# A change to a kernel

A Trainium2 kernel in Tile for eight cores. Each change is traced through the code before it is run; then its result is given, and at the end why.

## The inputs

From the reference program:

~~~python
kernel_name = 'mk_flamingo_gated_d2_seqx_r4_5016f5'
~~~

The reference program's inputs, by name, type and shape, before any split over the cores:

~~~text
x: bfloat16 [8, 256, 512]
ctx_2048: bfloat16 [8, 256, 512]
g_xattn: bfloat16 [2]
g_ffn: bfloat16 [2]
L0_xattn_Wh: bfloat16 [4, 128, 128]
L0_xattn_wg_w: bfloat16 [512, 512]
L0_xattn_wo_w: bfloat16 [512, 512]
L0_xattn_gn_gamma: bfloat16 [512]
L0_xattn_gn_beta: bfloat16 [512]
L0_ffn_W_up: bfloat16 [512, 512]
L0_ffn_W_down: bfloat16 [512, 512]
L0_ffn_W_gate: bfloat16 [8, 512]
L0_ffn_W_expert: bfloat16 [512, 512]
L1_ffn_w_gate: bfloat16 [512, 64]
L1_ffn_w_shared_up: bfloat16 [512, 256]
L1_ffn_w_shared_down: bfloat16 [128, 512]
L1_ffn_w_up: bfloat16 [64, 512, 128]
L1_ffn_w_down: bfloat16 [64, 64, 512]
~~~

## The kernel

This version passes the check below.

~~~python
from contextlib import ExitStack
import ml_dtypes
import numpy as np
import concourse.bass as bass
from concourse import mybir
BF = mybir.dt.bfloat16
HF = mybir.dt.float16
F32 = mybir.dt.float32
ALU = mybir.AluOpType
ACT = mybir.ActivationFunctionType
AX = mybir.AxisListType
NC8 = [list(range(8))]
D = 512
NE = 64
NPAIR = 33
NTANH = 3
GUARD_ENGINES = (mybir.EngineType.PE, mybir.EngineType.Activation, mybir.EngineType.DVE)
SC = float(1.0 / np.sqrt(32.0))
def input_shard_spec():
    return {"x": (None, ("core_a", "core_b", "hbm"), None)}
def _tables():
    S, H = 256, 4
    gam = 1.0 - 2.0 ** (-5.0 - np.arange(H, dtype=np.float64))
    idx = np.arange(S, dtype=np.float64)
    expo = idx[None, :] - idx[:, None]
    Dm = np.where(expo[None] <= 0, gam[:, None, None] ** expo[None], 0.0)
    Dn = Dm / np.sqrt(Dm.sum(-1))[:, None, :]
    Dn = Dn / np.sqrt(128.0)
    dn = np.zeros((8, 128, 256), np.float32)
    for c in range(8):
        dn[c] = Dn[:, 32 * c : 32 * c + 32, :].reshape(128, 256)
    pre = np.zeros((8, 4, 2, 8, 256), np.float32)
    b = np.arange(8)
    for c in range(8):
        for half in range(2):
            bp = 4 * half + np.arange(4)
            for R in range(8):
                m = (bp[:, None] < b[None, :]) | ((bp[:, None] == b[None, :]) & (R < c))
                pre[c, :, half, R, :] = np.repeat(m.astype(np.float32), 32, axis=1)
    p = np.arange(128)
    tri = ((p[:, None] < p[None, :]) & (p[:, None] // 32 == p[None, :] // 32)).astype(np.float32)
    bind = (p[:, None] // 32 == np.arange(4)[None, :]).astype(np.float32)
    return dn, pre, tri, bind
def kernel(tc, ins, outs):
    nc = tc.nc
    V, S, G, PE, SY = nc.vector, nc.scalar, nc.gpsimd, nc.tensor, nc.sync
    dn, pre, tri, bind = _tables()
    bf = ml_dtypes.bfloat16
    dn_d = nc.inline_tensor(dn, name="dn_tab")
    pre_d = nc.inline_tensor(pre.astype(bf), name="pre_tab")
    cst_d = nc.inline_tensor(np.concatenate([np.eye(128, dtype=np.float32), tri, bind], axis=1).astype(bf), name="cst_tab")
    idh_d = nc.inline_tensor(np.eye(128, dtype=np.float16), name="idh_tab")
    pid = nc.sync.partition_id()
    S.preload_act_table_set("natural_log_exp_and_others")
    with ExitStack() as st:
        pool = st.enter_context(tc.sbuf_pool(name="sb", bufs=1))
        work = st.enter_context(tc.sbuf_pool(name="wk", bufs=2))
        ps = st.enter_context(tc.psum_pool(name="ps", bufs=4))
        psu = st.enter_context(tc.psum_pool(name="psu", bufs=2))
        acc = st.enter_context(tc.psum_pool(name="acc", bufs=1))
        dram = st.enter_context(tc.tile_pool(name="dr", bufs=1, space=bass.MemoryType.DRAM))
        stA = st.enter_context(ExitStack())
        pa_ = stA.enter_context(tc.sbuf_pool(name="sba", bufs=1))
        def bank(dt=F32, n=512, name="bk"):
            return ps.tile([128, n], dt, name=name, tag="bk")
        def evac2(out, in_, n):
            V.tensor_copy(out[:, 0 : n // 2], in_[:, 0 : n // 2])
            S.copy(out[:, n // 2 : n], in_[:, n // 2 : n])
        warm = pa_.tile([128, D], BF, name="warm")
        V.memset(warm[:], 0.0)
        def warm_up(n):
            pw_ = bank(name="pwarm")
            for _ in range(n):
                PE.matmul(out=pw_[:], lhsT=warm[:, 0:128], rhs=warm[:], start=True, stop=True)
        cst = pool.tile([128, 260], BF, name="cst")
        idh = pool.tile([128, 128], HF, name="idh")
        xb = pa_.tile([128, 2, D], BF, name="xb")
        ctx = pa_.tile([128, 16, D], BF, name="ctx")
        wh = pa_.tile([128, 4, 128], BF, name="wh")
        wg = pa_.tile([128, 4, D], BF, name="wg")
        wo = pa_.tile([128, 4, D], BF, name="wo")
        wup = pa_.tile([128, 4, D], BF, name="wup")
        wdn = pa_.tile([128, 4, D], BF, name="wdn")
        wex = pa_.tile([128, 4, D], BF, name="wex")
        wgt = pa_.tile([8, D], BF, name="wgt")
        cown = pool.tile([128, 2, D], BF, name="cown")
        dnm = pa_.tile([128, 256], F32, name="dnm")
        prem = pool.tile([4, 2, 8, 256], BF, name="prem")
        gam = pa_.tile([128, D], BF, name="gam")
        bet = pa_.tile([128, D], BF, name="bet")
        gates = pool.tile([128, 4], BF, name="gates")
        wgate1 = pool.tile([128, 4, NE], BF, name="wgate1")
        wsu = pool.tile([128, 4, 256], BF, name="wsu")
        wup1 = pool.tile([128, NE, 4, 128], BF, name="wup1")
        def ktile(w):
            return w[:, :].rearrange("(k p) d -> p k d", p=128)
        def bcast(v, n):
            return v[:].rearrange("(o n) -> o n", o=1).to_broadcast([128, n])
        SY.dma_start(out=xb[:], in_=ins["x"][:, :, :].rearrange("b j d -> (b j) d").rearrange("(t p) d -> p t d", p=128))
        SY.dma_start(out=idh[:], in_=idh_d[:, :])
        SY.dma_start(out=cst[:], in_=cst_d[:, :])
        SY.dma_start(out=wh[:], in_=ins["L0_xattn_Wh"][:, :, :].rearrange("h d e -> d h e"))
        cf = ins["ctx_2048"][:, :, :].rearrange("b s d -> (b s) d").rearrange("(q p) d -> p q d", p=128)
        for i in range(4):
            SY.dma_start(out=ctx[:, 4 * i : 4 * i + 4, :], in_=cf[:, 4 * i : 4 * i + 4, :])
        SY.dma_start(out=dnm[:], in_=dn_d[bass.ds(pid, 1), :, :].rearrange("o p t -> (o p) t"))
        SY.dma_start(out=wg[:], in_=ktile(ins["L0_xattn_wg_w"]))
        SY.dma_start(out=gam[:], in_=bcast(ins["L0_xattn_gn_gamma"], D))
        SY.dma_start(out=bet[:], in_=bcast(ins["L0_xattn_gn_beta"], D))
        SY.dma_start(out=gates[:, 0:2], in_=bcast(ins["g_xattn"], 2))
        SY.dma_start(out=gates[:, 2:4], in_=bcast(ins["g_ffn"], 2))
        SY.dma_start(out=wo[:], in_=ktile(ins["L0_xattn_wo_w"]))
        SY.dma_start(out=wup[:], in_=ktile(ins["L0_ffn_W_up"]))
        SY.dma_start(out=wdn[:], in_=ktile(ins["L0_ffn_W_down"]))
        SY.dma_start(out=wex[:], in_=ktile(ins["L0_ffn_W_expert"]))
        SY.dma_start(out=wgt[:], in_=ins["L0_ffn_W_gate"][:, :])
        for T in range(2):
            SY.dma_start(out=cown[:, T, :], in_=ins["ctx_2048"][4 * T : 4 * T + 4, bass.ds(pid * 32, 32), :])
        SY.dma_start(out=wgate1[:], in_=ins["L1_ffn_w_gate"][:, :].rearrange("(p k) e -> p k e", k=4))
        SY.dma_start(out=prem[:], in_=pre_d[bass.ds(pid, 1), :, :, :, :].rearrange("o b h r t -> (o b) h r t"))
        SY.dma_start(out=wsu[:], in_=ins["L1_ffn_w_shared_up"][:, :].rearrange("(p k) e -> p k e", k=4))
        upv = ins["L1_ffn_w_up"][:, :, :].rearrange("e (p k) h -> p e k h", k=4)
        for i in range(8):
            SY.dma_start(out=wup1[:, 8 * i : 8 * i + 8, :, :], in_=upv[:, 8 * i : 8 * i + 8, :, :])
        ident = cst[:, 0:128]
        trim = cst[:, 128:256]
        bindm = cst[:, 256:260]
        nhalf = pool.tile([128, 2], F32, name="nhalf")
        G.memset(nhalf[:], -0.5)
        one4 = pool.tile([4, 1], BF, name="one4")
        G.memset(one4[:], 1.0)
        warm_up(9)
        epsl = pool.tile([128, 2], F32, name="epsl")
        G.memset(epsl[:, 0:1], 1e-5)
        G.memset(epsl[:, 1:2], 1e-3)
        tg = pool.tile([128, 4], F32, name="tg")
        V.tensor_scalar(out=tg[:], in0=gates[:], scalar1=2.0, scalar2=80.0, op0=ALU.mult, op1=ALU.min)
        S.activation(out=tg[:], in_=tg[:], func=ACT.Exp)
        V.tensor_scalar(out=tg[:], in0=tg[:], scalar1=1.0, scalar2=None, op0=ALU.add)
        V.reciprocal(out=tg[:], in_=tg[:])
        V.tensor_scalar(out=tg[:], in0=tg[:], scalar1=-2.0, scalar2=1.0, op0=ALU.mult, op1=ALU.add)
        def ln_stats(src, eps_col, name, pool_pow=False):
            st6 = work.tile([128, 6], F32, name=name + "s")
            mv = work.tile([128, 2], F32, name=name + "m")
            rs = work.tile([128, 1], F32, name=name + "r")
            V.bn_stats(out=st6[:], in_=src)
            V.bn_aggr(out=mv[:], in_=st6[:])
            if pool_pow:
                V.tensor_scalar(out=rs[:], in0=mv[:, 1:2], scalar1=epsl[:, eps_col : eps_col + 1], scalar2=None, op0=ALU.add)
                G.tensor_tensor(out=rs[:], in0=rs[:], in1=nhalf[:, 0:1], op=ALU.pow)
            else:
                S.activation(out=rs[:], in_=mv[:, 1:2], func=ACT.Ln, bias=epsl[:, eps_col : eps_col + 1])
                S.activation(out=rs[:], in_=rs[:], func=ACT.Exp, scale=-0.5)
            return mv, rs
        def layernorm(src, out, name, pool_pow=False):
            mv, rs = ln_stats(src, 0, name, pool_pow)
            V.tensor_scalar(out=out, in0=src, scalar1=mv[:, 0:1], scalar2=rs[:], op0=ALU.subtract, op1=ALU.mult)
        def transpose_tile(src, dst, strided=False, name="ptt"):
            pt = bank(HF, 1024, name)
            for k in range(4):
                a = src[:, k::4] if strided else src[:, k * 128 : (k + 1) * 128]
                PE.transpose(out=pt[:, k * 128 : k * 128 + 128], in_=a, identity=idh[:])
            evac2(dst.rearrange("p k t -> p (k t)"), pt, 512)
        xf = pa_.tile([128, 2, D], F32, name="xf")
        xT1 = pa_.tile([128, 2, 4, 128], HF, name="xT1")
        for T in range(2):
            xn1 = work.tile([128, D], HF, name="xn")
            layernorm(xb[:, T, :], xn1[:], "l1")
            transpose_tile(xn1, xT1[:, T])
        G.tensor_copy(xf[:], xb[:])
        pw = bank(BF, 1024, "pw")
        whT = pa_.tile([128, 4, 128], BF, name="whT")
        for h in range(4):
            PE.transpose(out=pw[:, h * 128 : h * 128 + 128], in_=wh[:, h, :], identity=ident)
        evac2(whT[:].rearrange("p h e -> p (h e)"), pw, 512)
        pm = bank()
        mh = pa_.tile([128, 4, 128], BF, name="mh")
        for h in range(4):
            PE.matmul(out=pm[:, h * 128 : h * 128 + 128], lhsT=whT[:, h, :], rhs=whT[:, h, :], start=True, stop=True)
        evac2(mh[:].rearrange("p h e -> p (h e)"), pm, 512)
        qT = pa_.tile([128, 4, 256], BF, name="qT")
        for T in range(2):
            pq = bank()
            for h in range(4):
                PE.matmul(out=pq[:, h * 128 : h * 128 + 128], lhsT=mh[:, h, :], rhs=xT1[:, T, h, :], start=True, stop=True)
            V.tensor_copy(qT[:, 0:2, T * 128 : T * 128 + 128], pq[:, 0:256].rearrange("p (h t) -> p h t", h=2))
            S.copy(qT[:, 2:4, T * 128 : T * 128 + 128], pq[:, 256:512].rearrange("p (h t) -> p h t", h=2))
        ctxT = pa_.tile([128, 4, 8, 256], BF, name="ctxT")
        psc = acc.tile([128, 256], F32, name="psc", tag="y0")
        def scores(b):
            for h in range(4):
                PE.matmul(
                    out=psc[32 * h : 32 * h + 32, :], lhsT=qT[:, h, b * 32 : b * 32 + 32], rhs=ctxT[:, h, b, :],
                    start=b == 0, stop=b == 7, tile_position=(0, 32 * h),
                )
        for b in range(8):
            pt = bank(BF, 1024, "ptc")
            for h in range(4):
                for th in range(2):
                    PE.transpose(
                        out=pt[:, h * 256 + th * 128 : h * 256 + th * 128 + 128],
                        in_=ctx[:, 2 * b + th, h * 128 : h * 128 + 128], identity=ident,
                    )
            V.tensor_copy(ctxT[:, 0:2, b, :], pt[:, 0:512].rearrange("p (h t) -> p h t", h=2))
            S.copy(ctxT[:, 2:4, b, :], pt[:, 512:1024].rearrange("p (h t) -> p h t", h=2))
            if b:
                scores(b - 1)
        scores(7)
        am = pa_.tile([128, 256], F32, name="am")
        am1 = pa_.tile([128, 256], F32, name="am1")
        ab = pa_.tile([128, 256], BF, name="ab")
        V.tensor_tensor(out=am[:], in0=psc[:], in1=dnm[:], op=ALU.mult)
        V.tensor_scalar(out=am1[:], in0=am[:], scalar1=1.0, scalar2=None, op0=ALU.max)
        V.scalar_tensor_tensor(out=ab[:], in0=am[:], scalar=-1.0, in1=am1[:], op0=ALU.mult, op1=ALU.max)
        Wg_ = pa_.tile([128, 2, D], HF, name="Wg_")
        Wb_ = pa_.tile([128, 2, D], HF, name="Wb_")
        for T in range(2):
            pg = bank()
            for k in range(4):
                PE.matmul(out=pg[:], lhsT=xT1[:, T, k, :], rhs=wg[:, k, :], start=k == 0, stop=k == 3)
            wr = work.tile([128, D], HF, name="wr")
            S.activation(out=wr[:], in_=pg[:], func=ACT.Relu)
            G.tensor_tensor(out=Wg_[:, T, :], in0=wr[:], in1=gam[:], op=ALU.mult)
            G.tensor_tensor(out=Wb_[:, T, :], in0=wr[:], in1=bet[:], op=ALU.mult)
        pa = bank(BF, 1024, "pa")
        for th in range(2):
            PE.transpose(out=pa[:, th * 128 : th * 128 + 128], in_=ab[:, th * 128 : th * 128 + 128], identity=ident)
        aT = pa_.tile([128, 2, 128], BF, name="aT")
        evac2(aT[:].rearrange("p a b -> p (a b)"), pa, 256)
        oT = pa_.tile([128, 2, 4, 128], BF, name="oT")
        for T in range(2):
            po = bank()
            for h in range(4):
                for b in range(4):
                    for th in range(2):
                        PE.matmul(
                            out=po[:, h * 128 + b * 32 : h * 128 + b * 32 + 32],
                            lhsT=ctx[:, 2 * (4 * T + b) + th, h * 128 : h * 128 + 128], rhs=aT[:, th, h * 32 : h * 32 + 32],
                            start=th == 0, stop=th == 1,
                        )
            evac2(oT[:, T].rearrange("p h t -> p (h t)"), po, 512)
        wupT = pa_.tile([128, 4, D], BF, name="wupT")
        wdnT = pa_.tile([128, 4, D], BF, name="wdnT")
        for src, dst in ((wup, wupT), (wdn, wdnT)):
            for kk in range(2):
                pt = bank(BF, 1024, "ptw")
                for k2 in range(2):
                    for o in range(4):
                        PE.transpose(
                            out=pt[:, k2 * 512 + o * 128 : k2 * 512 + o * 128 + 128],
                            in_=src[:, o, (2 * kk + k2) * 128 : (2 * kk + k2) * 128 + 128], identity=ident,
                        )
                evac2(dst[:, 2 * kk : 2 * kk + 2, :].rearrange("p k o -> p (k o)"), pt, 1024)
        wgtT = pa_.tile([128, 4, 8], BF, name="wgtT")
        pt = bank(BF, 1024, "ptg")
        for k in range(4):
            PE.transpose(out=pt[:, k * 8 : k * 8 + 8], in_=wgt[:, k * 128 : k * 128 + 128], identity=ident[0:8, 0:8])
        S.copy(wgtT[:].rearrange("p k e -> p (k e)"), pt[:, 0:32])
        v1 = pool.tile([128, 4, 8, 33], BF, name="v1")
        G.memset(v1[:, :, :, 32:33], 1.0)
        pt = bank(BF, 1024, "ptv")
        for k in range(4):
            for T in range(2):
                PE.transpose(out=pt[:, k * 256 + T * 128 : k * 256 + T * 128 + 128], in_=cown[:, T, k * 128 : k * 128 + 128], identity=ident)
        for k in range(4):
            S.copy(v1[:, k, :, 0:32], pt[:, k * 256 : k * 256 + 256].rearrange("p (g c) -> p g c", g=8))
        kmax = pool.tile([4, 2], F32, name="kmax")
        for T in range(2):
            sq = work.tile([128, D], BF, name="sq")
            G.tensor_tensor(out=sq[:], in0=cown[:, T, :], in1=cown[:, T, :], op=ALU.mult)
            pn = bank()
            PE.matmul(out=pn[0:4, :], lhsT=bindm, rhs=sq[:], start=True, stop=True)
            V.reduce_max(out=kmax[:, T : T + 1], in_=pn[0:4, :], axis=AX.X)
        wyT = pa_.tile([128, 2, 4, 128], HF, name="wyT")
        x1 = pa_.tile([128, 2, D], F32, name="x1")
        pOs = []
        for T in range(2):
            pO = bank()
            pOs.append(pO)
            for h in range(4):
                PE.matmul(out=pO[:, h * 128 : h * 128 + 128], lhsT=oT[:, T, h, :], rhs=wh[:, h, :], start=True, stop=True)
        wys = []
        for T in range(2):
            mvo, rso = ln_stats(pOs[T][:], 1, "lo")
            nmr = work.tile([128, 1], F32, name="nmr")
            V.scalar_tensor_tensor(out=nmr[:], in0=mvo[:, 0:1], scalar=-1.0, in1=rso[:], op0=ALU.mult, op1=ALU.mult)
            z = work.tile([128, D], HF, name="z")
            S.activation(out=z[:], in_=pOs[T][:], func=ACT.Identity, scale=rso[:], bias=nmr[:])
            wy = work.tile([128, D], HF, name="xn")
            V.tensor_tensor(out=z[:], in0=z[:], in1=Wg_[:, T, :], op=ALU.mult)
            V.tensor_tensor(out=wy[:], in0=z[:], in1=Wb_[:, T, :], op=ALU.add)
            wys.append(wy)
        for T in range(2):
            transpose_tile(wys[T], wyT[:, T])
        for T in range(2):
            p_ = bank()
            for k in range(4):
                PE.matmul(out=p_[:], lhsT=wyT[:, T, k, :], rhs=wo[:, k, :], start=k == 0, stop=k == 3)
            V.scalar_tensor_tensor(out=x1[:, T, :], in0=p_[:], scalar=tg[:, 0:1], in1=xf[:, T, :], op0=ALU.mult, op1=ALU.add)
        xT2 = pa_.tile([128, 2, 4, 128], HF, name="xT2")
        uT = pa_.tile([128, 2, 4, 128], HF, name="uT")
        x2 = pool.tile([128, 2, D], F32, name="x2")
        qb = pool.tile([128, 2, D], HF, name="qb")
        for T in range(2):
            xn2 = work.tile([128, D], HF, name="xn")
            layernorm(x1[:, T, :], xn2[:], "l2")
            transpose_tile(xn2, xT2[:, T])
        for T in range(2):
            pl = bank()
            for k in range(4):
                PE.matmul(out=pl[:, 0:8], lhsT=xT2[:, T, k, :], rhs=wgtT[:, k, :], start=k == 0, stop=k == 3)
            t8 = work.tile([128, 8], F32, name="t8")
            V.max(out=t8[:], in_=pl[:, 0:8])
            e2 = work.tile([128, 1], F32, name="e2")
            V.tensor_tensor(out=e2[:], in0=t8[:, 1:2], in1=t8[:, 0:1], op=ALU.subtract)
            S.activation(out=e2[:], in_=e2[:], func=ACT.Exp)
            r1 = work.tile([128, 1], F32, name="r1")
            V.tensor_scalar(out=r1[:], in0=e2[:], scalar1=1.0, scalar2=None, op0=ALU.add)
            V.reciprocal(out=r1[:], in_=r1[:])
            rw = work.tile([128, 1], F32, name="rw")
            V.scalar_tensor_tensor(out=rw[:], in0=e2[:], scalar=r1[:], in1=r1[:], op0=ALU.mult, op1=ALU.add)
            V.tensor_tensor(out=rw[:], in0=rw[:], in1=tg[:, 2:3], op=ALU.mult)
            pu = bank()
            for o in range(4):
                for k in range(4):
                    PE.matmul(out=pu[:, o * 128 : o * 128 + 128], lhsT=wupT[:, k, o * 128 : o * 128 + 128], rhs=xT2[:, T, k, :], start=k == 0, stop=k == 3)
            pe_ = bank()
            for k in range(4):
                PE.matmul(out=pe_[:], lhsT=xT2[:, T, k, :], rhs=wex[:, k, :], start=k == 0, stop=k == 3)
            ud = uT[:, T].rearrange("p k t -> p (k t)")
            V.tensor_scalar(out=ud[:, 0:256], in0=pu[:, 0:256], scalar1=0.0, scalar2=None, op0=ALU.max)
            S.activation(out=ud[:, 256:512], in_=pu[:, 256:512], func=ACT.Relu)
            V.scalar_tensor_tensor(out=x1[:, T, :], in0=pe_[:], scalar=rw[:], in1=x1[:, T, :], op0=ALU.mult, op1=ALU.add)
            pd = bank()
            for k in range(4):
                PE.matmul(out=pd[:], lhsT=uT[:, T, k, :], rhs=wdnT[:, k, :], start=k == 0, stop=k == 3)
            V.scalar_tensor_tensor(out=x2[:, T, :], in0=pd[:], scalar=tg[:, 2:3], in1=x1[:, T, :], op0=ALU.mult, op1=ALU.add)
            layernorm(x2[:, T, :], qb[:, T, :], "l3", pool_pow=T == 1)
        S.preload_act_table_set("exp_and_others")
        stA.close()
        pb_ = st.enter_context(tc.sbuf_pool(name="sbb", bufs=1, reuse_waits="tile"))
        wdn1 = pb_.tile([128, NPAIR, D], BF, name="wdn1")
        SY.dma_start(out=wdn1[:, 32, :], in_=ins["L1_ffn_w_shared_down"][:, :])
        dnv = ins["L1_ffn_w_down"][:, :, :].rearrange("(j e2) h d -> (e2 h) j d", e2=2)
        for i in range(4):
            SY.dma_start(out=wdn1[:, 8 * i : 8 * i + 8, :], in_=dnv[:, 8 * i : 8 * i + 8, :])
        rT = pb_.tile([128, 2, 4, 128], HF, name="rT")
        x3 = pb_.tile([128, 2, D], F32, name="x3")
        xT4 = pb_.tile([128, 2, 4, 128], HF, name="xT4")
        every = [pb_.tile([4, 8, NE], BF, name="every%d" % T) for T in range(2)]
        gt = [pb_.tile([128, 32, 128], BF, name="gt%d" % T) for T in range(2)]
        hT = [pb_.tile([128, NPAIR, 128], BF, name="hT%d" % T) for T in range(2)]
        fin = [pb_.tile([128, 8, D], BF, name="fin%d" % T) for T in range(2)]
        flags = pool.tile([1, 2], mybir.dt.int32, name="flags")
        def score_bound(T):
            sq = work.tile([128, D], BF, name="sq")
            V.tensor_tensor(out=sq[:], in0=qb[:, T, :], in1=qb[:, T, :], op=ALU.mult)
            pn = bank()
            PE.matmul(out=pn[0:4, :], lhsT=bindm, rhs=sq[:], start=True, stop=True)
            qm = work.tile([4, 2], F32, name="qm")
            V.reduce_max(out=qm[:, 0:1], in_=pn[0:4, :], axis=AX.X)
            pr_ = work.tile([4, 1], BF, name="prd")
            V.tensor_tensor(out=pr_[:], in0=qm[:, 0:1], in1=kmax[:, T : T + 1], op=ALU.mult)
            pf = bank()
            PE.matmul(out=pf[0:1, 0:1], lhsT=pr_[:], rhs=one4[:], start=True, stop=True)
            V.tensor_scalar(out=flags[:, T : T + 1], in0=pf[0:1, 0:1], scalar1=4900.0 * 32.0, scalar2=None, op0=ALU.is_gt)
        def normalise(T, pr):
            for i in range(2):
                prv = pr[i][:, 0:264].rearrange("p (m c) -> p m c", c=33)
                rc = work.tile([128, 8], F32, name="rc")
                V.reciprocal(out=rc[:], in_=prv[:, :, 32])
                V.tensor_tensor(
                    out=rT[:, T, 2 * i : 2 * i + 2, :].rearrange("p m (g c) -> p (m g) c", c=32), in0=prv[:, :, 0:32],
                    in1=rc[:].rearrange("p (m o) -> p m o", o=1).to_broadcast([128, 8, 32]), op=ALU.mult,
                )
        def attend(T, true_max):
            pr = [acc.tile([128, 512], F32, name="pr%d" % i, tag="y%d" % i) for i in range(2)]
            for g4 in range(4):
                sl = slice(32 * g4, 32 * g4 + 32)
                nmb = None
                if true_max:
                    nmb = pb_.tile([128, 4, 128], BF, name="nmb", bufs=1)
                    for mt in range(4):
                        pq = bank()
                        PE.matmul(out=pq[:], lhsT=qb[sl, T, mt * 128 : mt * 128 + 128], rhs=cown[sl, T, :], start=True, stop=True, tile_position=(32 * g4, 0))
                        mx = work.tile([128, 1], F32, name="mx")
                        V.reduce_max(out=mx[:], in_=pq[:], axis=AX.X)
                        V.tensor_scalar(out=mx[:], in0=mx[:], scalar1=-1.0, scalar2=None, op0=ALU.mult)
                        V.tensor_copy(nmb[:, mt, :], mx[:].to_broadcast([128, 128]))
                pT = work.tile([128, 4, D], BF, name="pT")
                for nt in range(4):
                    pk = bank(name="pk")
                    PE.matmul(out=pk[:], lhsT=cown[sl, T, nt * 128 : nt * 128 + 128], rhs=qb[sl, T, :], start=True, stop=not true_max, tile_position=(32 * g4, 0))
                    if true_max:
                        for mt in range(4):
                            PE.matmul(out=pk[:, mt * 128 : mt * 128 + 128], lhsT=nmb[:, mt, :], rhs=ident, start=False, stop=mt == 3)
                    S.activation(out=pT[:, nt, :], in_=pk[:], func=ACT.Exp, scale=SC)
                for mt in range(4):
                    o = (mt % 2) * 132 + g4 * 33
                    for nt in range(4):
                        PE.matmul(out=pr[mt // 2][:, o : o + 33], lhsT=pT[:, nt, mt * 128 : mt * 128 + 128], rhs=v1[:, nt, 4 * T + g4, :], start=nt == 0, stop=nt == 3)
            normalise(T, pr)
        def guard(T):
            rv = nc.values_load(flags[0:1, T : T + 1], engines=GUARD_ENGINES, min_val=0, max_val=1)
            with tc.If(rv > 0):
                attend(T, True)
        for T in range(2):
            score_bound(T)
        def after_attention(T):
            pt = bank(HF, 1024, "ptr")
            for mt in range(4):
                PE.transpose(out=pt[:, mt * 128 : mt * 128 + 128], in_=rT[:, T, mt, :], identity=idh[:])
            V.scalar_tensor_tensor(out=x3[:, T, :], in0=pt[:, 0:512], scalar=tg[:, 1:2], in1=x2[:, T, :], op0=ALU.mult, op1=ALU.add)
            xn4 = work.tile([128, D], HF, name="xn")
            layernorm(x3[:, T, :], xn4[:], "l4", pool_pow=True)
            transpose_tile(xn4, xT4[:, T], strided=True)
        def routing(T):
            pl = bank()
            for k in range(4):
                PE.matmul(out=pl[:, 0:NE], lhsT=xT4[:, T, k, :], rhs=wgate1[:, k, :], start=k == 0, stop=k == 3)
            lgt = work.tile([128, NE], F32, name="lgt")
            V.tensor_copy(lgt[:], pl[:, 0:NE])
            m8 = work.tile([128, 8], F32, name="m8")
            sel = work.tile([128, NE], BF, name="sel")
            V.max(out=m8[:], in_=lgt[:])
            V.tensor_scalar(out=sel[:], in0=lgt[:], scalar1=m8[:, 5:6], scalar2=None, op0=ALU.is_ge)
            pc = bank()
            PE.matmul(out=pc[0:4, 0:NE], lhsT=bindm, rhs=sel[:], start=True, stop=True)
            cnt = work.tile([4, NE], BF, name="cnt")
            V.tensor_copy(cnt[:], pc[0:4, 0:NE])
            with tc.collective(replica_groups=NC8, shared_outs=[every[T][:]], sems=1) as cc:
                (recv,) = cc.sems
                cc.remote_dma_broadcast_einops(every[T][:], cnt[:], remote_sem=recv, repeat="R p f -> S p R f")
                cc.wait_inc(recv, 16, acquire=[every[T][:]])
            sg = work.tile([128, NE], F32, name="sg")
            S.activation(out=sg[:], in_=lgt[:], func=ACT.Tanh, scale=0.5)
            V.scalar_tensor_tensor(out=sg[:], in0=sg[:], scalar=1.0, in1=sel[:], op0=ALU.add, op1=ALU.mult)
            sw = work.tile([128, 1], F32, name="sw")
            V.reduce_sum(out=sw[:], in_=sg[:], axis=AX.X)
            V.reciprocal(out=sw[:], in_=sw[:])
            V.tensor_scalar(out=sg[:], in0=sg[:], scalar1=sw[:], scalar2=None, op0=ALU.mult)
            return sel, sg
        def routing_b(T, sel, sg):
            pp = bank()
            PE.matmul(out=pp[:, 0:NE], lhsT=trim, rhs=sel[:], start=True, stop=False)
            for half in range(T + 1):
                for R in range(8):
                    PE.matmul(
                        out=pp[:, 0:NE], lhsT=prem[:, half, R, T * 128 : T * 128 + 128], rhs=every[half][:, R, :],
                        start=False, stop=half == T and R == 7,
                    )
            wt = work.tile([128, NE], BF, name="wt")
            V.scalar_tensor_tensor(out=wt[:], in0=pp[:, 0:NE], scalar=256.0, in1=sg[:], op0=ALU.is_lt, op1=ALU.mult)
            pt = bank(BF, 1024, "ptw2")
            PE.transpose(out=pt[0:NE, 0:128], in_=wt[:], identity=ident)
            wT = work.tile([NE, 128], BF, name="wT")
            V.tensor_copy(wT[:], pt[0:NE, 0:128])
            wTd = dram.tile([NE, 128], BF, name="wTd%d" % T)
            SY.dma_start(out=wTd[:], in_=wT[:])
            wTv = wTd[:].rearrange("(j e2) t -> e2 j t", e2=2)
            for q in range(2):
                for e2_ in range(2):
                    SY.dma_start(
                        out=gt[T][64 * e2_ : 64 * e2_ + 64, 16 * q : 16 * q + 16, :],
                        in_=wTv[e2_ : e2_ + 1, 16 * q : 16 * q + 16, :].to_broadcast([64, 16, 128]),
                    )
        nup = [0]
        def up_bank():
            nup[0] += 1
            return psu.tile([128, 512], F32, name="pu", tag="up") if nup[0] % 2 else bank(name="pu")
        def gated(T, hs, g_, v_, lo, n, tanh_):
            if tanh_:
                th = pb_.tile([128, 512], F32, name="th", bufs=2)
                S.activation(out=th[lo, 0:n], in_=g_, func=ACT.Tanh, scale=0.5)
                V.scalar_tensor_tensor(out=th[lo, 0:n], in0=th[lo, 0:n], scalar=1.0, in1=g_, op0=ALU.add, op1=ALU.mult)
                V.scalar_tensor_tensor(out=hs, in0=th[lo, 0:n], scalar=0.5, in1=v_, op0=ALU.mult, op1=ALU.mult)
            else:
                sgt = work.tile([128, 512], BF, name="sgt")
                S.activation(out=sgt[lo, 0:n], in_=g_, func=ACT.Silu)
                V.tensor_tensor(out=hs, in0=sgt[lo, 0:n], in1=v_, op=ALU.mult)
        def up_shared(T):
            pu = up_bank()
            for half in range(2):
                for k in range(4):
                    PE.matmul(out=pu[:, half * 128 : half * 128 + 128], lhsT=wsu[:, k, 128 * half : 128 * half + 128], rhs=xT4[:, T, k, :], start=k == 0, stop=k == 3)
            gated(T, hT[T][:, 32, :], pu[:, 128:256], pu[:, 0:128], slice(0, 128), 128, False)
        def up_block(T, jj, tanh_):
            hs = hT[T][:, 4 * jj : 4 * jj + 4, :].rearrange("p j t -> p (j t)")
            for par in range(2):
                lo = slice(64 * par, 64 * par + 64)
                pu = up_bank()
                for a in range(4):
                    e = 2 * (4 * jj + a) + par
                    for k in range(4):
                        PE.matmul(out=pu[:, a * 128 : a * 128 + 128], lhsT=wup1[:, e, k, :], rhs=xT4[:, T, k, :], start=k == 0, stop=k == 3)
                gated(T, hs[lo, :], pu[0:64, :], pu[64:128, :], lo, 512, tanh_)
        def gate_block(T, jj):
            hs = hT[T][:, 4 * jj : 4 * jj + 4, :].rearrange("p j t -> p (j t)")
            G.tensor_tensor(out=hs, in0=hs, in1=gt[T][:, 4 * jj : 4 * jj + 4, :].rearrange("p j t -> p (j t)"), op=ALU.mult)
        def moe_down(T):
            yo = pb_.tile([128, D], BF, name="yo%d" % T)
            py = acc.tile([128, D], F32, name="py", tag="y%d" % T)
            order = [32] + list(range(32))
            for n_, j in enumerate(order):
                PE.matmul(out=py[:], lhsT=hT[T][:, j, :], rhs=wdn1[:, j, :], start=n_ == 0, stop=n_ == 32)
            V.scalar_tensor_tensor(out=yo[:], in0=py[:], scalar=tg[:, 3:4], in1=x3[:, T, :], op0=ALU.mult, op1=ALU.add)
            with tc.collective(replica_groups=NC8, shared_outs=[fin[T][:]], sems=1) as cc:
                (recv,) = cc.sems
                cc.remote_dma_broadcast_einops(fin[T][:], yo[:], remote_sem=recv, repeat="R p f -> S p R f")
                cc.wait_inc(recv, 16, acquire=[fin[T][:]])
            ov = outs[0][:, :, :].rearrange("(t b) (r j) d -> t b j r d", t=2, r=8)
            for b in range(4):
                SY.dma_start(out=ov[T, b], in_=fin[T][32 * b : 32 * b + 32, :, :])
        attend(0, False)
        guard(0)
        after_attention(0)
        ra = [routing(0)]
        attend(1, False)
        for jj in range(NTANH):
            up_block(0, jj, True)
        guard(1)
        after_attention(1)
        ra.append(routing(1))
        routing_b(0, *ra[0])
        up_shared(0)
        for jj in range(NTANH, 8):
            up_block(0, jj, False)
        for jj in range(8):
            gate_block(0, jj)
        routing_b(1, *ra[1])
        moe_down(0)
        up_shared(1)
        for jj in range(8):
            up_block(1, jj, False)
            gate_block(1, jj)
        moe_down(1)
~~~

## The check

Each version is built for the chip and then run in the instruction-level simulator with its race detector on. The run must end, and the outputs must be finite and agree with the reference within bounds. A version can fail by a data race, a semaphore race, a deadlock, NaN or inf, wrong values, a read of memory that it has not written, or a refusal by the build. The simulator fills memory that was never written with NaN and refuses most reads of bytes that still belong to an earlier tile. Tile gives a tile its slot at its first write; tiles of one tag take their slots in the order in which the code first writes them, while other ready work may be reordered; a deadlock over slots is found when the kernel is built. The race detector takes semaphore waits and drains, with what follows from them, as order. Queue order serves between TensorE's matmuls and transposes, except in the row-tile case below; on another engine it does not order a compute instruction's write after an earlier compute instruction's read, whatever the distance. It also counts as data races, when nothing orders them, two engines on one PSUM bank and 32-partition quadrant, reads included; two matmuls from different row tiles of one tiling mode into one bank and quadrant; and two Pool instructions in which different Q7 cores both read or both write the same 16 partitions, the cores being counted from each operand's start partition. A wait on an engine's compute instruction covers its earlier compute instructions. Most reads of SBUF or PSUM bytes last written under another tensor's name are refused, padding included.

## Change 1, to the kernel above

~~~diff
--- before.py
+++ after.py
@@ -13,7 +13,6 @@
 D = 512
 NE = 64
 NPAIR = 33
-NTANH = 3
 GUARD_ENGINES = (mybir.EngineType.PE, mybir.EngineType.Activation, mybir.EngineType.DVE)
 SC = float(1.0 / np.sqrt(32.0))
 def input_shard_spec():
@@ -51,7 +50,7 @@
     cst_d = nc.inline_tensor(np.concatenate([np.eye(128, dtype=np.float32), tri, bind], axis=1).astype(bf), name="cst_tab")
     idh_d = nc.inline_tensor(np.eye(128, dtype=np.float16), name="idh_tab")
     pid = nc.sync.partition_id()
-    S.preload_act_table_set("natural_log_exp_and_others")
+    S.preload_act_table_set("exp_and_others")
     with ExitStack() as st:
         pool = st.enter_context(tc.sbuf_pool(name="sb", bufs=1))
         work = st.enter_context(tc.sbuf_pool(name="wk", bufs=2))
@@ -130,30 +129,23 @@
         one4 = pool.tile([4, 1], BF, name="one4")
         G.memset(one4[:], 1.0)
         warm_up(9)
-        epsl = pool.tile([128, 2], F32, name="epsl")
-        G.memset(epsl[:, 0:1], 1e-5)
-        G.memset(epsl[:, 1:2], 1e-3)
         tg = pool.tile([128, 4], F32, name="tg")
         V.tensor_scalar(out=tg[:], in0=gates[:], scalar1=2.0, scalar2=80.0, op0=ALU.mult, op1=ALU.min)
         S.activation(out=tg[:], in_=tg[:], func=ACT.Exp)
         V.tensor_scalar(out=tg[:], in0=tg[:], scalar1=1.0, scalar2=None, op0=ALU.add)
         V.reciprocal(out=tg[:], in_=tg[:])
         V.tensor_scalar(out=tg[:], in0=tg[:], scalar1=-2.0, scalar2=1.0, op0=ALU.mult, op1=ALU.add)
-        def ln_stats(src, eps_col, name, pool_pow=False):
+        def ln_stats(src, eps, name):
             st6 = work.tile([128, 6], F32, name=name + "s")
             mv = work.tile([128, 2], F32, name=name + "m")
             rs = work.tile([128, 1], F32, name=name + "r")
             V.bn_stats(out=st6[:], in_=src)
             V.bn_aggr(out=mv[:], in_=st6[:])
-            if pool_pow:
-                V.tensor_scalar(out=rs[:], in0=mv[:, 1:2], scalar1=epsl[:, eps_col : eps_col + 1], scalar2=None, op0=ALU.add)
-                G.tensor_tensor(out=rs[:], in0=rs[:], in1=nhalf[:, 0:1], op=ALU.pow)
-            else:
-                S.activation(out=rs[:], in_=mv[:, 1:2], func=ACT.Ln, bias=epsl[:, eps_col : eps_col + 1])
-                S.activation(out=rs[:], in_=rs[:], func=ACT.Exp, scale=-0.5)
+            V.tensor_scalar(out=rs[:], in0=mv[:, 1:2], scalar1=eps, scalar2=None, op0=ALU.add)
+            G.tensor_tensor(out=rs[:], in0=rs[:], in1=nhalf[:, 0:1], op=ALU.pow)
             return mv, rs
-        def layernorm(src, out, name, pool_pow=False):
-            mv, rs = ln_stats(src, 0, name, pool_pow)
+        def layernorm(src, out, name):
+            mv, rs = ln_stats(src, 1e-5, name)
             V.tensor_scalar(out=out, in0=src, scalar1=mv[:, 0:1], scalar2=rs[:], op0=ALU.subtract, op1=ALU.mult)
         def transpose_tile(src, dst, strided=False, name="ptt"):
             pt = bank(HF, 1024, name)
@@ -281,7 +273,7 @@
                 PE.matmul(out=pO[:, h * 128 : h * 128 + 128], lhsT=oT[:, T, h, :], rhs=wh[:, h, :], start=True, stop=True)
         wys = []
         for T in range(2):
-            mvo, rso = ln_stats(pOs[T][:], 1, "lo")
+            mvo, rso = ln_stats(pOs[T][:], 1e-3, "lo")
             nmr = work.tile([128, 1], F32, name="nmr")
             V.scalar_tensor_tensor(out=nmr[:], in0=mvo[:, 0:1], scalar=-1.0, in1=rso[:], op0=ALU.mult, op1=ALU.mult)
             z = work.tile([128, D], HF, name="z")
@@ -335,8 +327,7 @@
             for k in range(4):
                 PE.matmul(out=pd[:], lhsT=uT[:, T, k, :], rhs=wdnT[:, k, :], start=k == 0, stop=k == 3)
             V.scalar_tensor_tensor(out=x2[:, T, :], in0=pd[:], scalar=tg[:, 2:3], in1=x1[:, T, :], op0=ALU.mult, op1=ALU.add)
-            layernorm(x2[:, T, :], qb[:, T, :], "l3", pool_pow=T == 1)
-        S.preload_act_table_set("exp_and_others")
+            layernorm(x2[:, T, :], qb[:, T, :], "l3")
         stA.close()
         pb_ = st.enter_context(tc.sbuf_pool(name="sbb", bufs=1, reuse_waits="tile"))
         wdn1 = pb_.tile([128, NPAIR, D], BF, name="wdn1")
@@ -350,7 +341,6 @@
         every = [pb_.tile([4, 8, NE], BF, name="every%d" % T) for T in range(2)]
         gt = [pb_.tile([128, 32, 128], BF, name="gt%d" % T) for T in range(2)]
         hT = [pb_.tile([128, NPAIR, 128], BF, name="hT%d" % T) for T in range(2)]
-        fin = [pb_.tile([128, 8, D], BF, name="fin%d" % T) for T in range(2)]
         flags = pool.tile([1, 2], mybir.dt.int32, name="flags")
         def score_bound(T):
             sq = work.tile([128, D], BF, name="sq")
@@ -373,37 +363,77 @@
                     out=rT[:, T, 2 * i : 2 * i + 2, :].rearrange("p m (g c) -> p (m g) c", c=32), in0=prv[:, :, 0:32],
                     in1=rc[:].rearrange("p (m o) -> p m o", o=1).to_broadcast([128, 8, 32]), op=ALU.mult,
                 )
-        def attend(T, true_max):
-            pr = [acc.tile([128, 512], F32, name="pr%d" % i, tag="y%d" % i) for i in range(2)]
+        npk = [0]
+        def pk_bank():
+            npk[0] += 1
+            return psu.tile([128, 512], F32, name="pk", tag="up") if npk[0] % 3 == 0 else bank(name="pk")
+        def pr_banks():
+            return [acc.tile([128, 512], F32, name="pr%d" % i, tag="y%d" % i) for i in range(2)]
+        def scoresT(T, g4, nt, nmb=None, pk=None):
+            sl = slice(32 * g4, 32 * g4 + 32)
+            if pk is None:
+                pk = pk_bank()
+            PE.matmul(out=pk[:], lhsT=cown[sl, T, nt * 128 : nt * 128 + 128], rhs=qb[sl, T, :], start=True, stop=nmb is None, tile_position=(32 * g4, 0))
+            if nmb is not None:
+                for mt in range(4):
+                    PE.matmul(out=pk[:, mt * 128 : mt * 128 + 128], lhsT=nmb[:, mt, :], rhs=ident, start=False, stop=mt == 3)
+            return pk
+        def weighted(T, g4, pT, pr):
+            for mt in range(4):
+                o = (mt % 2) * 132 + g4 * 33
+                for nt in range(4):
+                    PE.matmul(out=pr[mt // 2][:, o : o + 33], lhsT=pT[:, nt, mt * 128 : mt * 128 + 128], rhs=v1[:, nt, 4 * T + g4, :], start=nt == 0, stop=nt == 3)
+        def attend_true_max(T):
+            pr = pr_banks()
+            pq = bank()
+            nmb = pb_.tile([128, 4, 128], BF, name="nmb", bufs=1)
+            pT = pb_.tile([128, 4, D], BF, name="pTs", bufs=1)
+            mx = work.tile([128, 1], F32, name="mx", bufs=1)
             for g4 in range(4):
                 sl = slice(32 * g4, 32 * g4 + 32)
-                nmb = None
-                if true_max:
-                    nmb = pb_.tile([128, 4, 128], BF, name="nmb", bufs=1)
-                    for mt in range(4):
-                        pq = bank()
-                        PE.matmul(out=pq[:], lhsT=qb[sl, T, mt * 128 : mt * 128 + 128], rhs=cown[sl, T, :], start=True, stop=True, tile_position=(32 * g4, 0))
-                        mx = work.tile([128, 1], F32, name="mx")
-                        V.reduce_max(out=mx[:], in_=pq[:], axis=AX.X)
-                        V.tensor_scalar(out=mx[:], in0=mx[:], scalar1=-1.0, scalar2=None, op0=ALU.mult)
-                        V.tensor_copy(nmb[:, mt, :], mx[:].to_broadcast([128, 128]))
-                pT = work.tile([128, 4, D], BF, name="pT")
+                for mt in range(4):
+                    PE.matmul(out=pq[:], lhsT=qb[sl, T, mt * 128 : mt * 128 + 128], rhs=cown[sl, T, :], start=True, stop=True, tile_position=(32 * g4, 0))
+                    V.reduce_max(out=mx[:], in_=pq[:], axis=AX.X)
+                    V.tensor_scalar(out=mx[:], in0=mx[:], scalar1=-1.0, scalar2=None, op0=ALU.mult)
+                    V.tensor_copy(nmb[:, mt, :], mx[:].to_broadcast([128, 128]))
                 for nt in range(4):
-                    pk = bank(name="pk")
-                    PE.matmul(out=pk[:], lhsT=cown[sl, T, nt * 128 : nt * 128 + 128], rhs=qb[sl, T, :], start=True, stop=not true_max, tile_position=(32 * g4, 0))
-                    if true_max:
-                        for mt in range(4):
-                            PE.matmul(out=pk[:, mt * 128 : mt * 128 + 128], lhsT=nmb[:, mt, :], rhs=ident, start=False, stop=mt == 3)
+                    pk = scoresT(T, g4, nt, nmb, pq)
                     S.activation(out=pT[:, nt, :], in_=pk[:], func=ACT.Exp, scale=SC)
-                for mt in range(4):
-                    o = (mt % 2) * 132 + g4 * 33
-                    for nt in range(4):
-                        PE.matmul(out=pr[mt // 2][:, o : o + 33], lhsT=pT[:, nt, mt * 128 : mt * 128 + 128], rhs=v1[:, nt, 4 * T + g4, :], start=nt == 0, stop=nt == 3)
+                weighted(T, g4, pT, pr)
             normalise(T, pr)
         def guard(T):
             rv = nc.values_load(flags[0:1, T : T + 1], engines=GUARD_ENGINES, min_val=0, max_val=1)
             with tc.If(rv > 0):
-                attend(T, True)
+                attend_true_max(T)
+        class Attend:
+            AHEAD = 4
+            def __init__(self, T):
+                self.T, self.pr, self.pk, self.pT, self.n, self.issued, self.ready = T, None, {}, None, 0, 0, []
+            def issue(self, upto):
+                while self.issued < min(upto, 16):
+                    self.pk[self.issued] = scoresT(self.T, self.issued // 4, self.issued % 4)
+                    self.issued += 1
+            def weigh(self):
+                if self.pr is None:
+                    self.pr = pr_banks()
+                for g4, pT in self.ready:
+                    weighted(self.T, g4, pT, self.pr)
+                self.ready = []
+            def run(self, upto):
+                while self.n < upto:
+                    i = self.n
+                    if i % 4 == 0:
+                        self.pT = work.tile([128, 4, D], BF, name="pT")
+                    self.issue(i + 1)
+                    S.activation(out=self.pT[:, i % 4, :], in_=self.pk.pop(i)[:], func=ACT.Exp, scale=SC)
+                    self.issue(i + 1 + self.AHEAD)
+                    self.n += 1
+                    if self.n % 4 == 0:
+                        self.ready.append((i // 4, self.pT))
+                    if self.pr is not None or upto == 16:
+                        self.weigh()
+                if upto == 16:
+                    normalise(self.T, self.pr)
         for T in range(2):
             score_bound(T)
         def after_attention(T):
@@ -412,7 +442,7 @@
                 PE.transpose(out=pt[:, mt * 128 : mt * 128 + 128], in_=rT[:, T, mt, :], identity=idh[:])
             V.scalar_tensor_tensor(out=x3[:, T, :], in0=pt[:, 0:512], scalar=tg[:, 1:2], in1=x2[:, T, :], op0=ALU.mult, op1=ALU.add)
             xn4 = work.tile([128, D], HF, name="xn")
-            layernorm(x3[:, T, :], xn4[:], "l4", pool_pow=True)
+            layernorm(x3[:, T, :], xn4[:], "l4")
             transpose_tile(xn4, xT4[:, T], strided=True)
         def routing(T):
             pl = bank()
@@ -433,8 +463,14 @@
                 cc.remote_dma_broadcast_einops(every[T][:], cnt[:], remote_sem=recv, repeat="R p f -> S p R f")
                 cc.wait_inc(recv, 16, acquire=[every[T][:]])
             sg = work.tile([128, NE], F32, name="sg")
-            S.activation(out=sg[:], in_=lgt[:], func=ACT.Tanh, scale=0.5)
-            V.scalar_tensor_tensor(out=sg[:], in0=sg[:], scalar=1.0, in1=sel[:], op0=ALU.add, op1=ALU.mult)
+            if T == 0:
+                S.activation(out=sg[:], in_=lgt[:], func=ACT.Exp, scale=-1.0)
+                V.tensor_scalar(out=sg[:], in0=sg[:], scalar1=1.0, scalar2=None, op0=ALU.add)
+                V.reciprocal(out=sg[:], in_=sg[:])
+                V.tensor_tensor(out=sg[:], in0=sg[:], in1=sel[:], op=ALU.mult)
+            else:
+                S.activation(out=sg[:], in_=lgt[:], func=ACT.Tanh, scale=0.5)
+                V.scalar_tensor_tensor(out=sg[:], in0=sg[:], scalar=1.0, in1=sel[:], op0=ALU.add, op1=ALU.mult)
             sw = work.tile([128, 1], F32, name="sw")
             V.reduce_sum(out=sw[:], in_=sg[:], axis=AX.X)
             V.reciprocal(out=sw[:], in_=sw[:])
@@ -468,23 +504,17 @@
         def up_bank():
             nup[0] += 1
             return psu.tile([128, 512], F32, name="pu", tag="up") if nup[0] % 2 else bank(name="pu")
-        def gated(T, hs, g_, v_, lo, n, tanh_):
-            if tanh_:
-                th = pb_.tile([128, 512], F32, name="th", bufs=2)
-                S.activation(out=th[lo, 0:n], in_=g_, func=ACT.Tanh, scale=0.5)
-                V.scalar_tensor_tensor(out=th[lo, 0:n], in0=th[lo, 0:n], scalar=1.0, in1=g_, op0=ALU.add, op1=ALU.mult)
-                V.scalar_tensor_tensor(out=hs, in0=th[lo, 0:n], scalar=0.5, in1=v_, op0=ALU.mult, op1=ALU.mult)
-            else:
-                sgt = work.tile([128, 512], BF, name="sgt")
-                S.activation(out=sgt[lo, 0:n], in_=g_, func=ACT.Silu)
-                V.tensor_tensor(out=hs, in0=sgt[lo, 0:n], in1=v_, op=ALU.mult)
+        def gated(T, hs, g_, v_, lo, n):
+            sgt = work.tile([128, 512], BF, name="sgt")
+            S.activation(out=sgt[lo, 0:n], in_=g_, func=ACT.Silu)
+            V.tensor_tensor(out=hs, in0=sgt[lo, 0:n], in1=v_, op=ALU.mult)
         def up_shared(T):
             pu = up_bank()
             for half in range(2):
                 for k in range(4):
                     PE.matmul(out=pu[:, half * 128 : half * 128 + 128], lhsT=wsu[:, k, 128 * half : 128 * half + 128], rhs=xT4[:, T, k, :], start=k == 0, stop=k == 3)
-            gated(T, hT[T][:, 32, :], pu[:, 128:256], pu[:, 0:128], slice(0, 128), 128, False)
-        def up_block(T, jj, tanh_):
+            gated(T, hT[T][:, 32, :], pu[:, 128:256], pu[:, 0:128], slice(0, 128), 128)
+        def up_block(T, jj):
             hs = hT[T][:, 4 * jj : 4 * jj + 4, :].rearrange("p j t -> p (j t)")
             for par in range(2):
                 lo = slice(64 * par, 64 * par + 64)
@@ -493,44 +523,46 @@
                     e = 2 * (4 * jj + a) + par
                     for k in range(4):
                         PE.matmul(out=pu[:, a * 128 : a * 128 + 128], lhsT=wup1[:, e, k, :], rhs=xT4[:, T, k, :], start=k == 0, stop=k == 3)
-                gated(T, hs[lo, :], pu[0:64, :], pu[64:128, :], lo, 512, tanh_)
+                gated(T, hs[lo, :], pu[0:64, :], pu[64:128, :], lo, 512)
         def gate_block(T, jj):
             hs = hT[T][:, 4 * jj : 4 * jj + 4, :].rearrange("p j t -> p (j t)")
             G.tensor_tensor(out=hs, in0=hs, in1=gt[T][:, 4 * jj : 4 * jj + 4, :].rearrange("p j t -> p (j t)"), op=ALU.mult)
-        def moe_down(T):
-            yo = pb_.tile([128, D], BF, name="yo%d" % T)
+        ov = outs[0][:, :, :].rearrange("(t b) (r j) d -> t b j r d", t=2, r=8)
+        def moe_down(T, cuts):
             py = acc.tile([128, D], F32, name="py", tag="y%d" % T)
             order = [32] + list(range(32))
-            for n_, j in enumerate(order):
-                PE.matmul(out=py[:], lhsT=hT[T][:, j, :], rhs=wdn1[:, j, :], start=n_ == 0, stop=n_ == 32)
-            V.scalar_tensor_tensor(out=yo[:], in0=py[:], scalar=tg[:, 3:4], in1=x3[:, T, :], op0=ALU.mult, op1=ALU.add)
-            with tc.collective(replica_groups=NC8, shared_outs=[fin[T][:]], sems=1) as cc:
-                (recv,) = cc.sems
-                cc.remote_dma_broadcast_einops(fin[T][:], yo[:], remote_sem=recv, repeat="R p f -> S p R f")
-                cc.wait_inc(recv, 16, acquire=[fin[T][:]])
-            ov = outs[0][:, :, :].rearrange("(t b) (r j) d -> t b j r d", t=2, r=8)
-            for b in range(4):
-                SY.dma_start(out=ov[T, b], in_=fin[T][32 * b : 32 * b + 32, :, :])
-        attend(0, False)
+            for c0, c1 in cuts:
+                for n_, j in enumerate(order):
+                    PE.matmul(out=py[:, c0:c1], lhsT=hT[T][:, j, :], rhs=wdn1[:, j, c0:c1], start=n_ == 0, stop=n_ == 32)
+                w_ = c1 - c0
+                yo = pb_.tile([128, w_], BF, name="yo%d_%d" % (T, c0))
+                fin = pb_.tile([128, 8, w_], BF, name="fin%d_%d" % (T, c0))
+                V.scalar_tensor_tensor(out=yo[:], in0=py[:, c0:c1], scalar=tg[:, 3:4], in1=x3[:, T, c0:c1], op0=ALU.mult, op1=ALU.add)
+                with tc.collective(replica_groups=NC8, shared_outs=[fin[:]], sems=1) as cc:
+                    (recv,) = cc.sems
+                    cc.remote_dma_broadcast_einops(fin[:], yo[:], remote_sem=recv, repeat="R p f -> S p R f")
+                    cc.wait_inc(recv, 16, acquire=[fin[:]])
+                for b in range(4):
+                    (SY, S)[b % 2].dma_start(out=ov[T, b, :, :, c0:c1], in_=fin[32 * b : 32 * b + 32, :, :])
+        a0, a1 = Attend(0), Attend(1)
+        a0.run(16)
+        a1.run(4)
         guard(0)
+        a1.run(16)
         after_attention(0)
         ra = [routing(0)]
-        attend(1, False)
-        for jj in range(NTANH):
-            up_block(0, jj, True)
         guard(1)
         after_attention(1)
         ra.append(routing(1))
         routing_b(0, *ra[0])
         up_shared(0)
-        for jj in range(NTANH, 8):
-            up_block(0, jj, False)
         for jj in range(8):
+            up_block(0, jj)
             gate_block(0, jj)
         routing_b(1, *ra[1])
-        moe_down(0)
+        moe_down(0, [(0, D)])
         up_shared(1)
         for jj in range(8):
-            up_block(1, jj, False)
+            up_block(1, jj)
             gate_block(1, jj)
-        moe_down(1)
+        moe_down(1, [(0, D // 2), (D // 2, D)])
~~~

### Trace

1. Hunks in order.
 - `NTANH` goes; the opening preload names `exp_and_others`.
 - `epsl` goes; `ln_stats` takes an immediate `eps` and always uses DVE add and Pool `pow` on `rs` and `nhalf`. The second preload goes.
 - The early `fin` tiles go.
 - `attend` becomes `scoresT`, `weighted`, `attend_true_max` and class `Attend`; `pk` uses tags `bk` and `up`; new tile `pTs`; `mx` has one buffer.
 - `routing(0)` computes the sigmoid through Exp.
 - `gated` and `up_block` lose the Tanh form and tile `th`.
 - `moe_down` takes `cuts`, with `yo`/`fin` tiles per cut and output DMAs on SP and ACT.
 - The driver order changes: `a1` straddles `guard(0)`, and every `up_block(0, jj)` follows `routing_b(0)`.

2. Names. Remaining uses of `epsl`, `NTANH`, `th`, `tanh_`, `pool_pow`, `attend(`: every caller that used one is rewritten (`layernorm` for l3 and l4, `ln_stats(..., 1e-3, "lo")`, `up_block(T, jj)`). `ov` is defined before `moe_down`. No dangling name.

3. `ln_stats`. `V.tensor_scalar(out=rs[:], in0=mv[:, 1:2], scalar1=eps, ...)` has an fp32 immediate, legal on DVE. `G.tensor_tensor(... nhalf[:, 0:1], op=ALU.pow)` has SBUF operands only; PSUM stays with `bn_stats`, so Pool never touches it. `nhalf` is written by `G.memset(nhalf[:], -0.5)` before the first l1 call. All Pool operands start at partition 0, so each core works on its own 16 partitions. The value is (var+eps)^-0.5, as with Ln and Exp. For "lo", `nmr` needs `rso`, which needs `bn_stats`, so ACT's read of `pOs[T]` follows DVE's read of that bank. Sound.

4. Tables. No Ln remains. The Trainium skill puts exp, tanh and relu in `exp_and_others`, copy and identity being fillers. Silu falls outside the listed names, but the compiler places a load before an activation needing another set, and the passing code already used Silu after this preload.

5. Space. `pTs` adds 4·512·2 = 4096 B per partition; `th` removed 2·2048 = 4096 B. `fin`: 8192 + 2·4096 = 16384 B, as before. `yo`: 1024 + 512 + 512 = 2048 B, as before. `mx` and `epsl` shrink. Growth is nil. PSUM: 4 + 2 + y0 + y1 = 8 banks.

6. `a0.run(16)`, slots. Trip 0: `issue(1)` writes pk0 (count 1, bk), Exp 0, `issue(5)` writes pk1 (2, bk), pk2 (3, up), pk3, pk4 (4, 5, bk). Four are live: three bk, one up. Middle trip i=7: Exp 7 frees pk7, then pk11 (count 12, up) is written; live 8 to 11 are counts 9 to 12, two up and two bk. Any four consecutive counts hold at most two multiples of 3 and at most three others. Last trip: `min(upto, 16)` stops issue. `pr` takes y0, y1 once `psc` has been read by `am`. `weigh` runs at n = 4, 8, 12, 16, so two `pT` slots suffice.

7. `a1.run(4)`, held over `guard(0)`. Counts 17 to 24; after Exp 0 to 3, pk4 to pk7 remain: counts 21 (up), 22, 23 (bk), 24 (up). Could the guard starve? `attend_true_max` takes one `pq = bank()` with two bk free, and passes `pq` as `pk`, so it never asks for tag `up`. Its `pr` needs y0, y1: `a0`'s `normalise` has ended that pair, and `a1.pr` is still None because `upto == 16` is false. `pTs` lives in `pb_`, so `a1`'s held `pT` blocks nothing. No slot cycle here.

8. `a1.run(16)`. Trip 4 takes the other `pT` slot, freed by `a0`'s last `weighted`; Exp 4; pk8 (25, bk) with 22 and 23 makes three bk. `weigh` then creates `pr` after the guard's pair and consumes group 0. Trip 5 writes pk9 (26, bk) after Exp 5 freed 22. Trip 6 writes pk10 (27, up) after Exp 4 freed 21. Trip 8 reuses group 0's `pT` slot, already weighed. First-write order on y0/y1 is a0, guard 0, a1, guard 1, py, matching the lifetimes.

9. Row tiles. Could two row tiles meet in one bank? A new `pk` in a slot waits for the Exp that read the old one, and that Exp waited for the old matmul. In the guard, `pq` is one tile across all `g4`: between `tile_position` values the last access is a DVE reduce or an ACT Exp, tracked as read-before-write. The `nmb` matmuls following the 32-row matmul are full-array, a different mode, as in the old body. `weighted` finishes each 33-column group over `nt` before the next start, so a cleared bit harms no open sum.

10. `mx` with one buffer: `reduce_max` writes it after `tensor_copy` read it, both on DVE. Queue order would not count, but it is one tile, and the framework records write-after-read per tile and emits the waits.

11. `guard` results. `normalise` in the If rewrites `rT[:, 0]`; `after_attention(0)` comes later, and `a1` writes only `rT[:, 1]`. The `flags` columns come from `score_bound`, before either. For normalised q the product bound is far below 4900·32 if the context is unit scale; the input generator is not printed.

12. `routing(0)`: 1/(1+exp(-l))·sel against (tanh(l/2)+1)·sel, twice that; division by `sw` removes the factor. The fp32 tile is written first by Exp.

13. `gate_block(0, jj)` after `up_block(0, jj)`: `hs` rows 0:64 and 64:128 are both written by par 0 and 1, `gt[0]` by the four DMAs of `routing_b(0)`, called earlier. `moe_down(0)` reads index 32 from `up_shared(0)`. All 33 are written.

14. `moe_down(1)`. Cut 0 writes `py[:, 0:256]`, 33 matmuls; DVE reads it; cut 1 starts at columns 256:512 of the same bank. Question: PE write beside DVE read? Same tile, same bank: the framework serialises two engines on one bank within a tensor, so cut 1's first matmul waits for `yo`. Its start clears the bank's written bits, not the data, and cut 0's sum is complete and already read.

15. Collectives. Each cut has its own `fin`, `yo` and `(recv,) = cc.sems`, with the unchanged `wait_inc(recv, 16, acquire=...)`. How semaphore numbers are assigned or recycled is unprinted. The output reads depend on the acquire, whichever of SP or ACT issues them; both are HWDGE. Shapes: `ov[T, b, :, :, c0:c1]` is [32, 8, w], as is `fin[32*b:...]`; cuts write disjoint columns.

16. ACT waiting on `fin` of T=0 before its T=1 Silus: peers' sends for T=0 depend only on their work up to `moe_down(0)`, so the wait has no cycle.

17. Weighing. No fault was followed to an end. The riskiest new access is the half-bank `py` write beside the DVE read, closed by bank-level serialisation within the tile; next are the four banks held over `guard(0)`, closed by the single `pq = bank()` and the late `pr_banks()`. The remaining doubt is the unprinted handling of the fifth collective. The forecast is that the version passes.

Verdict before the run: it passes the check (chance of passing: 83 in 100).

### Result

The version passed the check.

## Why change 1 passed

A near version deadlocked:

~~~text
concourse.bass_interp.DeadlockException: Deadlock detected!
Tile bk_994 (needed by I-990, BassTileConditionalBlock from kernel.py::405) is waiting for a slot of tag 'bk' (without tag= or offset=, a tile's tag is its name) of pool 'ps' (bufs=4); only 2 of that tag's slots are held (by pk_952, pk_955), but this control-flow block can't start until as many are free as its body uses.
If the tiles on a line above must be live at the same time, raise bufs= for their tag or give some of them another tag.
Core 0, ins I-1280, InstActivation from kernel.py::421 deadlocked waiting for instruction I-1235, InstActivation from kernel.py::400 to start in instruction I-1280
[cut]
~~~

From that version to this one:

~~~diff
--- before.py
+++ after.py
@@ -370,7 +370,8 @@
         def pr_banks():
             return [acc.tile([128, 512], F32, name="pr%d" % i, tag="y%d" % i) for i in range(2)]
-        def scoresT(T, g4, nt, nmb=None):
+        def scoresT(T, g4, nt, nmb=None, pk=None):
             sl = slice(32 * g4, 32 * g4 + 32)
-            pk = pk_bank()
+            if pk is None:
+                pk = pk_bank()
             PE.matmul(out=pk[:], lhsT=cown[sl, T, nt * 128 : nt * 128 + 128], rhs=qb[sl, T, :], start=True, stop=nmb is None, tile_position=(32 * g4, 0))
             if nmb is not None:
@@ -385,17 +386,17 @@
         def attend_true_max(T):
             pr = pr_banks()
+            pq = bank()
+            nmb = pb_.tile([128, 4, 128], BF, name="nmb", bufs=1)
+            pT = pb_.tile([128, 4, D], BF, name="pTs", bufs=1)
+            mx = work.tile([128, 1], F32, name="mx", bufs=1)
             for g4 in range(4):
                 sl = slice(32 * g4, 32 * g4 + 32)
-                nmb = pb_.tile([128, 4, 128], BF, name="nmb", bufs=1)
                 for mt in range(4):
-                    pq = bank()
                     PE.matmul(out=pq[:], lhsT=qb[sl, T, mt * 128 : mt * 128 + 128], rhs=cown[sl, T, :], start=True, stop=True, tile_position=(32 * g4, 0))
-                    mx = work.tile([128, 1], F32, name="mx")
                     V.reduce_max(out=mx[:], in_=pq[:], axis=AX.X)
                     V.tensor_scalar(out=mx[:], in0=mx[:], scalar1=-1.0, scalar2=None, op0=ALU.mult)
                     V.tensor_copy(nmb[:, mt, :], mx[:].to_broadcast([128, 128]))
-                pT = work.tile([128, 4, D], BF, name="pT")
                 for nt in range(4):
-                    pk = scoresT(T, g4, nt, nmb)
+                    pk = scoresT(T, g4, nt, nmb, pq)
                     S.activation(out=pT[:, nt, :], in_=pk[:], func=ACT.Exp, scale=SC)
                 weighted(T, g4, pT, pr)
@@ -408,9 +409,15 @@
             AHEAD = 4
             def __init__(self, T):
-                self.T, self.pr, self.pk, self.pT, self.n, self.issued = T, None, {}, None, 0, 0
+                self.T, self.pr, self.pk, self.pT, self.n, self.issued, self.ready = T, None, {}, None, 0, 0, []
             def issue(self, upto):
                 while self.issued < min(upto, 16):
                     self.pk[self.issued] = scoresT(self.T, self.issued // 4, self.issued % 4)
                     self.issued += 1
+            def weigh(self):
+                if self.pr is None:
+                    self.pr = pr_banks()
+                for g4, pT in self.ready:
+                    weighted(self.T, g4, pT, self.pr)
+                self.ready = []
             def run(self, upto):
                 while self.n < upto:
@@ -421,9 +428,9 @@
                     S.activation(out=self.pT[:, i % 4, :], in_=self.pk.pop(i)[:], func=ACT.Exp, scale=SC)
                     self.issue(i + 1 + self.AHEAD)
-                    if i % 4 == 3:
-                        if self.pr is None:
-                            self.pr = pr_banks()
-                        weighted(self.T, i // 4, self.pT, self.pr)
                     self.n += 1
+                    if self.n % 4 == 0:
+                        self.ready.append((i // 4, self.pT))
+                    if self.pr is not None or upto == 16:
+                        self.weigh()
                 if upto == 16:
                     normalise(self.T, self.pr)
~~~

The riskiest place is `guard(0)`, now placed after `a1.run(4)`, which stops with four score tiles issued ahead. Their `pk_bank` counts are 21 to 24, so 21 and 24 take `up`, while 22 and 23 hold two of the four `bk` slots. The near version's message shows the same state: two slots held, and a conditional block that cannot start until as many are free as its body uses. That rule comes from the message.

The near body made a `pq = bank()` per `mt` and a `pk_bank()` per score tile. It therefore needed more than the two free `bk` slots, likely all four. The tiles holding the others are read only by `a1.run(16)`, and the message shows an Exp of `run` (I-1280, line 421) waiting for an Exp of the block's body (I-1235, line 400) to start.

In this version `pq = bank()` is made once and passed on by `scoresT(T, g4, nt, nmb, pq)`, so the body needs one `bk` slot and no `up` slot.

By the code, two further claims would also have crossed. The near `run` took `pr_banks()` at trip 3 and wrote y0 and y1 before the guard's own pair, and the near body's `pk_bank()` calls also drew on tag `up`, whose two slots counts 21 and 24 hold. `weigh` now defers the first, and passing `pq` on removes the second. The printed message names neither, and neither alone was run. No slot of tag `pT` was held over the block there, because the near `run` had weighed group 0 before the guard. It is the deferral that holds a `pT` over the block, and `pTs` keeps the body off that tag.

On a chip. No chip run of this version is shown, and a pass in the simulator leaves that open.

The trace in hindsight. Step 7 decided it: it counted 21 (up), 22, 23 (bk), 24 (up), found one `pq = bank()` against two free `bk` slots, and saw y0 and y1 untouched and `pTs` separate. The two held slots in the near message match that count.

Step 6 is false in "`weigh` runs at n = 4, 8, 12, 16": with `upto == 16` it is called on all sixteen trips, and `ready` is non-empty only at those four.

Step 17 put the half-bank `py` write above the held banks; the near run points to the banks. Step 11's context scale and step 15's semaphore assignment rested on unprinted lines; the pass settles the second for the simulated run only. It does not show the context scale, since a correct guarded block would also pass if entered.

To carry over. When a Tile conditional block is moved between the two halves of a software pipeline, count per tag the slots that the first half still holds, and compare the free ones with what the whole body of the block uses.
